# A change to a kernel

A Trainium2 kernel in raw Bass. Each change is traced through the code before it is run; then its result is given, and at the end why.

## The inputs

From the reference program:

~~~python
kernel_name = 'mk_gnn_resnorm_d1_gnn_r8_0c3a28'
_drawn_inputs = setup_inputs
def setup_inputs(seed: int=0):
    np.random.seed(seed)
    _w = jnp.asarray
    def _rec_inputs():
        import jax
        import jax.numpy as jnp
        _gk = jax.random.key(seed)
        x = -0.000202 + 1 * jax.random.normal(jax.random.fold_in(_gk, 1), (12500, 128), jnp.float32)
        src = jax.random.randint(jax.random.fold_in(_gk, 2), (200000,), 0, 12500, jnp.int32)
        dst = jnp.minimum((12500 * jax.random.uniform(jax.random.fold_in(_gk, 3), (200000,)) ** 2.0).astype(jnp.int32), 99999)
        _o = jnp.argsort(dst, stable=True)
        src = src[_o]
        dst = dst[_o]
        edge_attr_128 = 7.68618e-05 + 1.00005 * jax.random.normal(jax.random.fold_in(_gk, 11), (200000, 128), jnp.float32)
        return (x, src, dst, edge_attr_128)
    x, src, dst, edge_attr_128 = _rec_inputs()
    def _L0_gnn_setup():
        import jax, jax.numpy as jnp
        import numpy as np
        HIDDEN = 128
        HEADS = 8
        HEAD_DIM = HIDDEN // HEADS
        N_NODES = 6250
        N_EDGES = 62500
        key = jax.random.key(seed)
        ks = jax.random.split(key, 12)
        s = 1.0 / np.sqrt(HIDDEN)
        inp = {'edge_state': jax.random.normal(ks[0], (N_NODES, HIDDEN), jnp.float32), 'lg_edge_index': jax.random.randint(ks[1], (2, N_EDGES), 0, N_NODES, jnp.int64), 'angle_emb': jax.random.normal(ks[2], (N_EDGES, HIDDEN), jnp.float32), 'Wq': jax.random.normal(ks[3], (HIDDEN, HIDDEN), jnp.float32) * s, 'bq': jnp.zeros((HIDDEN,), jnp.float32), 'Wk': jax.random.normal(ks[4], (HIDDEN, HIDDEN), jnp.float32) * s, 'bk': jnp.zeros((HIDDEN,), jnp.float32), 'Wv': jax.random.normal(ks[5], (HIDDEN, HIDDEN), jnp.float32) * s, 'bv': jnp.zeros((HIDDEN,), jnp.float32), 'We': jax.random.normal(ks[6], (HIDDEN, HIDDEN), jnp.float32) * s, 'Wskip': jax.random.normal(ks[7], (HIDDEN, HIDDEN), jnp.float32) * s, 'bskip': jnp.zeros((HIDDEN,), jnp.float32), 'Wbeta': jax.random.normal(ks[8], (3 * HIDDEN, 1), jnp.float32) * s, 'ln_gamma': jnp.ones((HIDDEN,), jnp.float32), 'ln_beta': jnp.zeros((HIDDEN,), jnp.float32)}
        return inp
    _L0_gnn_all = _L0_gnn_setup()
    _L0_gnn_in = {k: v for k, v in _L0_gnn_all.items() if k in ('Wq', 'bq', 'Wk', 'bk', 'Wv', 'bv', 'We', 'Wskip', 'bskip', 'Wbeta', 'ln_gamma', 'ln_beta')}
    del _L0_gnn_all
    return {'x': x, 'src': src, 'dst': dst, 'edge_attr_128': edge_attr_128, 'L0_gnn_Wq': _L0_gnn_in['Wq'], 'L0_gnn_bq': _L0_gnn_in['bq'], 'L0_gnn_Wk': _L0_gnn_in['Wk'], 'L0_gnn_bk': _L0_gnn_in['bk'], 'L0_gnn_Wv': _L0_gnn_in['Wv'], 'L0_gnn_bv': _L0_gnn_in['bv'], 'L0_gnn_We': _L0_gnn_in['We'], 'L0_gnn_Wskip': _L0_gnn_in['Wskip'], 'L0_gnn_bskip': _L0_gnn_in['bskip'], 'L0_gnn_Wbeta': _L0_gnn_in['Wbeta'], 'L0_gnn_ln_gamma': _L0_gnn_in['ln_gamma'], 'L0_gnn_ln_beta': _L0_gnn_in['ln_beta']}
def setup_inputs(seed=0):
    import zlib
    import numpy as np
    out = dict(_drawn_inputs(seed))
    spreads = {'L0_gnn_bq': (0.0, 0.386),
     'L0_gnn_bk': (0.0, 0.8),
     'L0_gnn_bv': (0.0, 0.1),
     'L0_gnn_bskip': (0.0, 0.1),
     'L0_gnn_ln_gamma': (1.0, 0.2),
     'L0_gnn_ln_beta': (0.0, 0.1)}
    factors = {}
    for name, (base, spread) in spreads.items():
        noise = np.random.default_rng([zlib.crc32(name.encode()), seed]).standard_normal(out[name].shape)
        drawn = base * np.exp(spread * noise) if base else spread * noise
        out[name] = jnp.asarray(drawn.astype(out[name].dtype))
    for name, factor in factors.items():
        out[name] = (out[name] * factor).astype(out[name].dtype)
    return out
~~~

## The kernel

This version passes the check below. Parts that the changes do not touch are left out, as marked.

~~~python
import math
from contextlib import ExitStack
import concourse.bass as bass
from concourse import mybir
F32 = mybir.dt.float32
BF16 = mybir.dt.bfloat16
I32 = mybir.dt.int32
ALU = mybir.AluOpType
ACT = mybir.ActivationFunctionType
AX_X = mybir.AxisListType.X
RMAX = bass.bass_isa.ReduceOp.max
P = 128
H = 8
D = 16
C = H * D
N_NODES = 12500
N_EDGES = 200000
TILES_G = 4
EDGES_G = TILES_G * P
TILES_Q = 2 * TILES_G
PAIRS = 2 * -(-N_EDGES // (4 * EDGES_G))
GROUPS = 2 * PAIRS
TILES = GROUPS * TILES_G
EDGES = TILES * P
BLOCKS = 99
ROWS = BLOCKS * P
# ... lines 27 to 29 left out
FP = PAIRS // 2
FK = GROUPS // FP
# ... lines 32 to 83 left out
def build(nc, xT, x, eaT, srcT, dstT, dst, edgeT, w, out):
    ctx = ExitStack()
    with ctx:
        def sb(name, shape, dt=F32):
            return ctx.enter_context(nc.sbuf_tensor(name, shape, dt))
        def ps(name, shape):
            return ctx.enter_context(nc.psum_tensor(name, shape, F32))
        def sem(name):
            return ctx.enter_context(nc.semaphore(name))
        kv_tab = nc.dram_tensor("kv_tab", (ROWS, 2 * C), F32).ap()
# ... lines 94 to 105 left out
        wt = wt_ps[:, 0:2 * TILES_Q * H].rearrange("p (a t h) -> p a t h", a=4, t=TILES_G)
# ... lines 107 to 116 left out
        gamma = sb("gamma", [P, 1])
        beta_ln = sb("beta_ln", [P, 1])
        ident = sb("ident", [P, P])
        ones_f = sb("ones_f", [1, P])
        iota_n = sb("iota_n", [P, P])
        iota_pn = sb("iota_pn", [P, P])
        part_id = sb("part_id", [P, 1])
        zeros = sb("zeros", [P, ZERO_W])
        xt_buf = sb("xt_buf", [P, TSLOTS, TB * P])
        tab_buf = sb("tab_buf", [P, TSLOTS, TB, 2 * C])
        bq_row = sb("bq_row", [1, C])
        src_all = sb("src_all", [P, TILES], I32)
        dst_all = sb("dst_all", [P, TILES], I32)
        neg_rel = sb("neg_rel", [P, TILES])
        first = sb("first", [1, GROUPS])
        first_b = sb("first_b", [P, GROUPS])
        rel_rows = sb("rel_rows", [PAIRS // 2, 2 * PAIR], BF16)
        bad = sb("bad", [P, 4])
        bad_all = sb("bad_all", [P, 1])
        flag = sb("flag", [P, 1], I32)
        lows = sb("lows", [P, PAIRS])
# ... lines 138 to 143 stand in the diff
        hot_ne = sb("hot_ne", [P, 4, EDGES_G])
        dist_en = sb("dist_en", [P, 2, TILES_G, P], BF16)
        hot_en = sb("hot_en", [P, 4, TILES_G, P])
        kve = sb("kve", [P, 4, TILES_G, 2, C])
        prod = sb("prod", [P, 2, EDGES_G])
        logit = sb("logit", [P, TILES * H])
        top = sb("top", [P, 2])
        neg_pair = sb("neg_pair", [1, 1])
        neg_max = sb("neg_max", [1, 2])
        used_b = sb("used_b", [P, PAIRS])
        neg_end = sb("neg_end", [P, 1])
        wv = sb("wv", [P, 4, TILES_G, AC])
        sums = sb("sums", [P, 4, AC])
        ends = sb("ends", [P, 2])
        edge_i = sb("edge_i", [FP, 4, FK], I32)
        edge_f = sb("edge_f", [FP, 4, FK])
        highs = sb("highs", [FP, FK])
        gaps = sb("gaps", [FP, 3, FK])
        unit_end = sb("unit_end", [FP, 1])
        again = sb("again", [FP, FK])
        put_i = sb("put_i", [FP, FK], I32)
        pair_id = sb("pair_id", [FP, PAIRS])
        own = sb("own", [FP, 2, PAIRS])
        own_junk = sb("own_junk", [FP, 2, PAIRS])
        alike = sb("alike", [FP, FK, GROUPS])
        lower = sb("lower", [FP, FK, GROUPS])
        negs = sb("negs", [FP, 2 + FK])
        scales = sb("scales", [FP, 2 + FK])
        firsts = prod[0:FP, :, :].rearrange("p s e -> p (s e)")[:, 0:FK * AC].rearrange("p (k c) -> p k c", k=FK)
        base = kv[0:FP, 0, :, :].rearrange("p t c -> p (t c)")[:, 0:FK * AC].rearrange("p (k c) -> p k c", k=FK)
        g_kve = kve[:, 2, 0, :, :]
        g_kv = kv[:, 0, 0, :]
        g_q = kv[:, 0, 1, 0:C]
# ... lines 177 to 183 left out
        g_own = kve[:, 0, :, :, :].rearrange("p t a c -> p (t a) c")
        g_peers = kve[:, 1, :, :, :].rearrange("p t a c -> p (t a) c")
# ... lines 186 to 188 left out
        g_low = kve[:, 3, :, :, :].rearrange("p t a c -> p (t a c)")[:, 0:BLOCKS * H]
# ... lines 190 to 232 left out
        spot_x = kv[0:FP, 1, :, :].rearrange("p t c -> p (t c)")[:, 0:FK * C].rearrange("p (k c) -> p k c", k=FK)
        h_sum = wv[:, 0, 0, :]
        h_xt = ea[:, 0, 0:P]
        h_xr = kv[:, 0, 0, 0:CG]
        h_mix = kv[:, 1, 0, 0:C]
        h_bent = kv[:, 2, 0, 0:P]
        h_row = kv[:, 3, 0, 0:C]
        h_junk = kv[:, 0, 1, 0:C]
        h_rz = kv[:, 0, 2, 0:H]
        h_gate = kv[:, 1, 2, 0:8]
        h_bn = kv[:, 2, 2, 0:6]
        h_mv = kv[:, 3, 2, 0:2]
        h_var = kv[:, 3, 3, 0:4]
# ... lines 246 to 250 left out
        zeros_ok = sem("zeros_ok")
        ident_ok = sem("ident_ok")
        row_cast = sem("row_cast")
        gate_ok = sem("gate_ok")
        bq_ok = sem("bq_ok")
        w_ok = sem("w_ok")
        xt_ld = [sem(f"xt_ld{s}") for s in range(TSLOTS)]
        tab_mm = sem("tab_mm")
        tab_ev = sem("tab_ev")
        tab_st = [sem(f"tab_st{s}") for s in range(TSLOTS)]
        zero_st = sem("zero_st")
        setup = sem("setup")
        first_mm = sem("first_mm")
        rel_st = sem("rel_st")
        bad_ok = sem("bad_ok")
        flag_ok = sem("flag_ok")
        low_ok = sem("low_ok")
        lows_ok = sem("lows_ok")
        wide_steps = sem("wide_steps")
        spread_ok = sem("spread_ok")
        wide_ok = sem("wide_ok")
        ea_ld = [sem(f"ea_ld{p}") for p in range(2)]
        row_ld = [sem(f"row_ld{p}") for p in range(2)]
        qw_ld = [sem(f"qw_ld{p}") for p in range(2)]
        kv_ld = [sem(f"kv_ld{s}") for s in range(4)]
        e_ok = sem("e_ok")
        q_ok = sem("q_ok")
        topT_ok = sem("topT_ok")
        maxb_ok = sem("maxb_ok")
        sum_ok = sem("sum_ok")
        hotne_ok = sem("hotne_ok")
        disten_ok = sem("disten_ok")
        negm_ok = sem("negm_ok")
        exp_ok = sem("exp_ok")
        denom_ok = sem("denom_ok")
        rowid_ok = sem("rowid_ok")
        sums_ok = sem("sums_ok")
        kve_ok = sem("kve_ok")
        prod_ok = sem("prod_ok")
        logit_ok = sem("logit_ok")
        top_ok = sem("top_ok")
        negp_ok = sem("negp_ok")
        max_ok = sem("max_ok")
        hoten_ok = sem("hoten_ok")
        wv_ok = sem("wv_ok")
        rows_st = [sem(f"rows_st{p}") for p in range(2)]
        load_free = sem("load_free")
        edge_ld = sem("edge_ld")
        gap_ok = sem("gap_ok")
        again_ok = sem("again_ok")
        put_ok = sem("put_ok")
        mask_ok = sem("mask_ok")
        lower_ok = sem("lower_ok")
        end_ok = sem("end_ok")
        negs_ok = sem("negs_ok")
        scales_ok = sem("scales_ok")
        firsts_ld = sem("firsts_ld")
        firsts_ok = sem("firsts_ok")
        base_ld = sem("base_ld")
        fix_mm = sem("fix_mm")
        fix_ok = sem("fix_ok")
        fix_st = sem("fix_st")
        sums_st = sem("sums_st")
        rows_ld = [sem(f"rows_ld{p}") for p in range(2)]
        rows_out = [sem(f"rows_out{p}") for p in range(4)]
        spot_ld = sem("spot_ld")
        spot_mm = sem("spot_mm")
        spot_ev = sem("spot_ev")
        spot_out = sem("spot_out")
        xr_mm = sem("xr_mm")
        turn_mm = sem("turn_mm")
        back_mm = sem("back_mm")
        xr_ev = sem("xr_ev")
        gexp_ok = sem("gexp_ok")
        keep_ok = sem("keep_ok")
        unit_ok = sem("unit_ok")
        bend_ok = sem("bend_ok")
        row_ev = sem("row_ev")
# ... lines 329 to 360 left out
        g_get = [sem(f"g_get{k}") for k in range(4)]
        g_go = sem("g_go")
        g_pe = sem("g_pe")
        g_dve = sem("g_dve")
        g_act = sem("g_act")
        store_free = sem("store_free")
        wskip_ok = sem("wskip_ok")
        stats_in = sem("stats_in")
        block = ctx.enter_context(nc.Block())
        kv_rows = kv_tab.rearrange("(r p b) c -> p r (b c)", p=P, b=TB)
        ahead_rows = q_tab[0:Q_AHEAD * UW, :].rearrange("(r p b) c -> p r (b c)", p=P, b=TB)
        sum_rows = sum_tab.rearrange("(b p) c -> p b c", p=P)
        out_rows = out.rearrange("(b p) c -> p b c", p=P)
        dst_line = dst.rearrange("(one e) -> one e", one=1)
        later_rows = sum_tab[1:ROWS, :]
        sum_zero = sum_tab.rearrange("(p j) c -> p (j c)", p=P)
        rounds = PAIRS // ROUND
        tab_banks = [e_ps[0], e_ps[1], q_ps[0], q_ps[1], sum_ps[0], sum_ps[1]]
        G_OWN, G_EXP, G_WV, G_DVE = 4, 18, 20, 23
        H_DVE, H_ACT, H_PE = 14, 10, 3
        at, ready = plan()
        build = query_plan()
# ... lines 383 to 388 stand in the diff
            return at[stage].get(t, [])
        def height(u):
            return P if u < UNITS else FP
        def q_blocks(r):
            return min(2, BLOCKS - 2 * r)
        def q_rows(r):
            b = q_blocks(r)
            return q_tab[r * UW:r * UW + b * P, :].rearrange("(p b) c -> p b c", b=b)
        def unit_sums(u):
            return u_sum[:, u % 4, :, :] if u < UNITS else base[:, 2 * (u - UNITS):2 * (u - UNITS) + 2, :]
        xr_to = sum_ps[0][:, AC:AC + 2 * CG].rearrange("p (k c) -> p k c", k=2)
        turn_to = sum_ps[1][:, AC:AC + UW].rearrange("p (k c) -> p k c", k=2)
        spot_to = e_ps[0][:, 0:FK * FP].rearrange("p (k c) -> p k c", k=FK)
        late_to = e_ps[1][:, 0:UW].rearrange("p (k c) -> p k c", k=2)
        back_step = {u: t for t, us in at["back"].items() for u in us}
        def back_to(u):
            return late_to if back_step[u] >= PAIRS + 2 else turn_to
        @block.sync
        def _(sp):
            for k, name in enumerate(("Wk", "Wv", "Wq")):
                sp.dma_start(w_kvq[:, k * C:(k + 1) * C], w[name]).then_inc(kvq_ld, 16)
            for k, name in enumerate(("bk", "bv", "bq")):
# ... lines 411 to 442 left out
                if r >= Q_AHEAD + 4:
                    sp.wait_ge(qrow_mm, r - Q_AHEAD - 3)
                n = q_blocks(r) * P
                sp.dma_start(xq[:, r % 4, 0:n], xT[:, r * UW:r * UW + n]).then_inc(xq_ld[r % 4], 16)
            def store_queries(r):
                sp.wait_ge(qrow_ev, r - Q_AHEAD + 1)
                sp.dma_start(q_rows(r), q_made[:, r % 4, 0:q_blocks(r), :]).then_inc(qrow_st[r % 4], 16)
            def queries_landed(r):
                sp.wait_ge(qrow_st[r % 4], 16 * len(range(r, Q_AHEAD - 1, -4)))
            def window(g):
                return sp.value_load(dst_all[0:1, g * TILES_G:g * TILES_G + 1], min_val=0, max_val=N_NODES)
            def load_edges(q):
                if q >= 2:
                    sp.wait_ge(e_ok, 2 * q - 2)
                sp.dma_start(ea[:, q % 2, :], eaT[:, q * PAIR:(q + 1) * PAIR]).then_inc(ea_ld[q % 2], 16)
            def load_row(q):
                if q >= 2:
                    sp.wait_ge(hotne_ok, 2 * q - 2)
                sp.dma_start(row_b[:, q % 2, :], rel_row[:, q * PAIR:(q + 1) * PAIR].to_broadcast([P, PAIR])
                             ).then_inc(row_ld[q % 2], 16)
            def load_queries(q):
                nodes = [window(2 * q + u) for u in range(2)]
                if q >= 2:
                    sp.wait_ge(q_ok, 2 * q - 2)
                    sp.sem_inc(load_free, 1)
                for u in range(2):
                    sp.dma_start(q_win[:, 2 * (q % 2) + u, :], q_tab[bass.ds(nodes[u], P), :]
                                 ).then_inc(qw_ld[q % 2], 16)
            def store(g):
                w0 = window(g)
                if g:
                    sp.wait_ge(sums_st, 16 * g)
                else:
                    sp.wait_ge(zero_st, 32)
                sp.sem_inc(store_free, 1)
                sp.wait_ge(sums_ok, g + 1)
                sp.dma_start(later_rows[bass.ds(w0, KEPT), :], sums[1:1 + KEPT, g % 4, :]).then_inc(sums_st, 16)
            def store_first(q):
                par = q % 2
                sp.dma_start(first_tab[2 * q:2 * q + 2, :].rearrange("(one u) c -> one u c", one=1),
                             sums[0:1, 2 * par:2 * par + 2, :]).then_inc(rows_st[par], 16)
            def load_firsts():
                for p in range(2):
                    sp.wait_ge(rows_st[p], 16 * (PAIRS // 2))
                sp.dma_start(firsts[:, :, :], first_tab.rearrange("(p k) c -> p k c", k=FK)).then_inc(firsts_ld, 16)
            def load_unit(u):
                sp.wait_ge(sums_st, 16 * ready[u])
                if u >= 4:
                    sp.wait_ge(mix_ok, u - 3)
# ... lines 492 to 513 left out
            with sp.If(grouped):
# ... lines 515 to 547 left out
                sp.wait_ge(spot_out, 16 * FK)
# ... lines 549 to 563 left out
            with sp.If(general):
# ... lines 565 to 568 left out
                def tile_load(t):
                    sp.dma_start(g_ea, eaT[:, bass.ds(t * P, P)]).then_inc(g_ld, 16)
                    sp.dma_start(g_dst, dst_line[:, bass.ds(t * P, P)].to_broadcast([P, P])).then_inc(g_ld, 16)
# ... lines 572 to 579 left out
                with sp.Fori(0, OUT_BLOCKS) as b:
# ... lines 581 to 583 left out
                    sp.sem_inc(store_free, 1)
                    sp.dma_start(out[bass.ds(b * P, P), :], h_row).then_inc(h_st, 16)
                    sp.wait_ge(h_st, 16 * b + 16)
                    sp.sem_inc(store_free, 1)
        @block.gpsimd
        def _(pool):
            pool.memset(zeros[:, :], 0.0).then_inc(zeros_ok, 1)
            pool.iota(iota_pn[:, :], [[-1, P]], base=0, channel_multiplier=1,
                      allow_small_or_imprecise_dtypes=True).then_inc(iota_ok, 1)
            pool.iota(iota_n[:, :], [[1, P]], base=0, channel_multiplier=0,
                      allow_small_or_imprecise_dtypes=True).then_inc(iota_ok, 1)
            pool.iota(part_id[:, :], [[0, 1]], base=0, channel_multiplier=1,
                      allow_small_or_imprecise_dtypes=True).then_inc(iota_ok, 1)
            pool.iota(pair_id[:, :], [[1, PAIRS]], base=0, channel_multiplier=-2,
                      allow_small_or_imprecise_dtypes=True).then_inc(iota_ok, 1)
            pool.wait_ge(setup, 9)
            pool.partition_all_reduce(bad_all[:, :], bad[:, 3:4], P, RMAX).then_inc(bad_ok, 1)
            pool.wait_ge(flag_ok, 1)
            grouped = pool.value_load(flag[0:1, 0:1], min_val=0, max_val=1)
            for r in range(TSLOTS):
                pool.wait_ge(tab_st[r], 16 * len(range(r, TAB_ROUNDS, TSLOTS)))
            def gather(q):
                par = q % 2
                for u in range(2):
# ... lines 608 to 619 stand in the diff
                pool.wait_ge(ix_ld, 16)
                for q in range(PAIRS):
                    gather(q)
                pool.wait_ge(kve_ok, kve_count(GROUPS - 3))
                for k in range(FK):
                    pool.indirect_dma_start(
                        out=spot_x[:, k, :], out_offset=None, in_=x[:, :],
                        in_offset=bass.IndirectOffsetOnAxis(ap=edge_i[:, 0, k:k + 1], axis=0),
                    ).then_inc(spot_ld, 16)
                pool.wait_ge(sums_st, 16 * GROUPS)
                for k in range(FK):
                    pool.indirect_dma_start(
                        out=base[:, k, :], out_offset=None, in_=sum_tab[:, :],
                        in_offset=bass.IndirectOffsetOnAxis(ap=edge_i[:, 0, k:k + 1], axis=0),
                    ).then_inc(base_ld, 16)
            pool.wait_ge(wide_steps, 2)
            pool.partition_all_reduce(spread[:, 2:4], spread[:, 0:2], P, RMAX).then_inc(spread_ok, 1)
            with pool.If(grouped):
                pool.wait_ge(put_ok, 1)
                for p in range(4):
                    pool.wait_ge(rows_out[p], 16 * ((UNITS + 3 - p) // 4))
                for k in range(FK):
                    u = UNITS + k // 2
                    if k % 2 == 0:
                        pool.wait_ge(norm_ok, u + 1)
                    pool.indirect_dma_start(
                        out=out[:, :], out_offset=bass.IndirectOffsetOnAxis(ap=put_i[:, k:k + 1], axis=0),
                        in_=u_row[0:FP, u % 4, k % 2, :], in_offset=None, bounds_check=OUT_BLOCKS * P - 1, oob_is_err=False,
# ... lines 648 to 650 left out
            with pool.If(general):
                def tile_rows(t):
                    pool.sem_inc(g_go, 1)
# ... lines 654 to 656 left out
                    pool.sem_inc(g_go, 1)
                    for k, (to, table, col) in enumerate(((g_kv, kv_tab, 0), (g_q, q_tab, 1), (g_old, sum_tab, 1),
                                                          (g_old_max[:, :], max_tab, 1))):
                        pool.indirect_dma_start(
                            out=to, out_offset=None, in_=table[:, :],
# ... lines 662 to 664 left out
                    pool.sem_inc(g_go, 1)
                    for k, (table, of) in enumerate(((sum_tab, g_new), (max_tab, g_max[:, :]))):
                        pool.indirect_dma_start(
                            out=table[:, :], out_offset=bass.IndirectOffsetOnAxis(ap=g_put[:, :], axis=0),
# ... lines 669 to 681 left out
        def _(pe):
# ... lines 683 to 704 left out
            def edge_part(q, par, u, i, first_use):
# ... lines 706 to 708 left out
                if not first_use:
                    pe.wait_ge(kve_ok, kve_count(g - 2))
                for t in range(TILES_G):
                    mm = pe.matmul(e_ps[u][:, t * P:(t + 1) * P],
                                   ea[:, par, (u * TILES_G + t) * P:(u * TILES_G + t + 1) * P], we[:, :],
                                   start=True, stop=True)
                mm.then_inc(e_ok, 1)
            def q_spread(q, par, u, i, first_use):
# ... lines 717 to 722 left out
                for t in range(TILES_G):
# ... lines 724 to 776 left out
            def turn_back(u, t):
# ... lines 778 to 780 left out
                if back_step[u] >= PAIRS + 2:
                    pe.wait_ge(kve_ok, kve_count(GROUPS - 1))
# ... lines 783 to 788 left out
            def node_sums(q, par, u, first_use=False):
# ... lines 790 to 816 left out
                for t in range(TILES_G):
                    mm = pe.matmul(sum_ps[u][:, 0:AC], hot_en[:, s, t, :], wv[:, s, t, :], start=(t == 0),
                                   stop=(t == TILES_G - 1))
# ... lines 820 to 834 left out
            with pe.If(grouped):
# ... lines 836 to 857 left out
                def fix_sums():
                    pe.wait_ge(mask_ok, 2 * FK + 2)
                    pe.wait_ge(prod_ok, GROUPS)
                    pe.wait_ge(firsts_ok, 2)
                    for k in range(FK):
                        for m in range(FK):
                            mm = pe.matmul(q_ps[k // 2][0:FP, (k % 2) * AC:(k % 2 + 1) * AC], alike[:, m, k:GROUPS:FK],
                                           firsts[:, m, :], start=(m == 0), stop=(m == FK - 1))
                        mm.then_inc(fix_mm, 1)
                def spot_turn():
                    pe.wait_ge(spot_ld, 16 * FK)
                    pe.wait_ge(kve_ok, kve_count(GROUPS - 1))
                    for k in range(FK):
                        mm = pe.transpose(spot_to[:, k, :], spot_x[:, k, :], ident[0:FP, 0:FP])
# ... lines 872 to 911 left out
        def _(act):
# ... lines 913 to 918 left out
            def edge_distance(q, u, first_use=False):
# ... lines 920 to 922 left out
                for t in range(TILES_G):
                    last = act.activation(dist_en[:, u, t, :], iota_n[:, :], ACT.Abs,
                                          bias=neg_rel[:, bass.ds(g * TILES_G + t, 1)])
# ... lines 926 to 1033 left out
            def spot_out_of_bank():
                act.wait_ge(spot_mm, 1)
                for v in range(2):
                    u = UNITS + v
                    act.wait_ge(back_mm, u - 7)
                    act.copy(u_xt[:, u % 8, :, 0:FP], spot_to[:, 2 * v:2 * v + 2, :]).then_inc(spot_ev, 1)
            def step(q, par, i, first=None):
# ... lines 1041 to 1051 left out
                if first == 0:
                    act.wait_ge(maxb_ok, 1)
                    act.copy(used_b[:, 0:LAG + 1], neg_ps.to_broadcast([P, LAG + 1])).then_inc(negm_ok, 1)
                weights(q, par, q - LAG + 1 if first is None else 1, first is None or first >= 2)
                edge_one_hot(q, par, 1, first is None or first >= 2)
            with act.If(grouped):
# ... lines 1058 to 1064 left out
                def end_scales():
# ... lines 1066 to 1069 left out
                    act.activation(scales[:, :], negs[:, :], ACT.Exp, scale=-1.0, bias=neg_end[0:FP, :]
# ... lines 1071 to 1116 left out
        def _(dve):
# ... lines 1118 to 1120 left out
            dve.tensor_scalar(ident[:, :], iota_pn[:, :], 0.0, None, ALU.is_equal).then_inc(ident_ok, 1)
# ... lines 1122 to 1125 left out
            def table_rows(r):
                if r >= TSLOTS:
                    dve.wait_ge(tab_st[r % TSLOTS], 16 * (r // TSLOTS))
                for b in range(TB):
                    bank = tab_banks[r % 2 * TB + b]
                    dve.wait_ge(tab_mm, r * TB + b + 1)
                    if r < Q_ROUNDS:
                        dve.tensor_tensor(q_ahead[:, r, b, :], bank[:, 2 * C:3 * C], b_kvq[:, 2 * C:3 * C], ALU.add)
                    dve.tensor_tensor(tab_buf[:, r % TSLOTS, b, :], bank[:, 0:2 * C], b_kvq[:, 0:2 * C], ALU.add
# ... lines 1135 to 1138 left out
            dve.tensor_copy(first[:, :], dst_all[0:1, 0:TILES:TILES_G]).then_inc(setup, 1)
# ... lines 1140 to 1148 left out
            dve.tensor_tensor(rel_rows[:, :].rearrange("p (g e) -> p g e", e=EDGES_G), rows4,
                              rows4[:, :, 0:1].to_broadcast([PAIRS // 2, 4, EDGES_G]),
                              ALU.subtract).then_inc(row_cast, 1)
            for r in range(6, 9):
                table_rows(r)
            rel3 = neg_rel[:, :].rearrange("p (g t) -> p g t", t=TILES_G)
            dve.tensor_tensor(rel3, first_b[:, :].unsqueeze(2).to_broadcast([P, GROUPS, TILES_G]), rel3,
                              ALU.subtract).then_inc(setup, 1)
            dve.memset(bad[:, 2:3], -1.0).then_inc(setup, 1)
            table_rows(9)
            dve.tensor_reduce(highs[:, :], dst_rows_f.rearrange("p (g e) -> p g e", e=EDGES_G), AX_X, ALU.max
                              ).then_inc(setup, 1)
            dve.wait_ge(edge_ld, 16)
            dve.tensor_copy(edge_f[:, :, :], edge_i[:, :, :]).then_inc(gap_ok, 1)
            dve.wait_ge(iota_ok, 4)
            dve.tensor_scalar(unit_end[:, :], part_id[0:FP, :], float(UW), float(UW - 1), ALU.mult, ALU.add).then_inc(gap_ok, 1)
            table_rows(10)
            table_rows(11)
            dve.wait_ge(setup, 7)
            dve.tensor_reduce(bad[:, 0:1], neg_rel[:, :], AX_X, ALU.max).then_inc(low_ok, 1)
            dve.wait_ge(gap_ok, 2)
            dve.tensor_tensor(gaps[:, 2, :], unit_end[:, :].to_broadcast([FP, FK]), edge_f[:, 3, :], ALU.subtract
                              ).then_inc(gap_ok, 1)
            dve.tensor_tensor(gaps[:, 0, :], highs[:, :], edge_f[:, 1, :], ALU.subtract).then_inc(gap_ok, 1)
            dve.scalar_tensor_tensor(gaps[:, 1, :], edge_f[:, 0, :], float(-KEPT), edge_f[:, 2, :], ALU.add, ALU.subtract
                                     ).then_inc(gap_ok, 1)
            dve.tensor_tensor(again[:, :], edge_f[:, 2, :], edge_f[:, 0, :], ALU.is_equal).then_inc(again_ok, 1)
            table_rows(12)
            table_rows(13)
            dve.wait_ge(gap_ok, 5)
            dve.tensor_reduce(bad[0:FP, 2:3], gaps[:, :, :].rearrange("p a k -> p (a k)"), AX_X, ALU.max).then_inc(low_ok, 1)
            dve.wait_ge(again_ok, 1)
            dve.scalar_tensor_tensor(put_i[:, :], again[:, :], float(ROWS), edge_f[:, 0, :], ALU.mult, ALU.add
                                     ).then_inc(put_ok, 1)
            table_rows(14)
            dve.tensor_reduce(bad[:, 1:2], neg_rel[:, :], AX_X, ALU.min, negate=True).then_inc(low_ok, 1)
            dve.wait_ge(low_ok, 3)
            dve.tensor_scalar(bad[:, 1:2], bad[:, 1:2], float(-KEPT), None, ALU.add).then_inc(setup, 1)
            dve.wait_ge(setup, 8)
            dve.tensor_reduce(bad[:, 3:4], bad[:, 0:3], AX_X, ALU.max).then_inc(setup, 1)
            for r in range(15, TAB_ROUNDS):
                table_rows(r)
            dve.memset(eps_b[:, :], EPS).then_inc(eps_ok, 1)
            dve.wait_ge(w_ld, 16 * W_DMAS)
            dve.tensor_tensor(w_out[:, :], wbeta[:, 0, :], wbeta[:, 2, :], ALU.add).then_inc(gate_ok, 1)
            dve.tensor_tensor(w_skip[:, :], wbeta[:, 2, :], wbeta[:, 1, :], ALU.subtract).then_inc(gate_ok, 1)
            dve.wait_ge(gate_ok, 2)
            dve.tensor_tensor_reduce(skip_junk[:, :], wskip[:, 0:C], w_skip[:, :], 1.0, 0.0, ALU.mult, ALU.add,
                                     wskip[:, C:CG]).then_inc(wskip_ok, 1)
            dve.tensor_copy(skip_row[:, 0:C], bskip[0:1, :])
            dve.wait_ge(wskip_ok, 1)
            dve.tensor_tensor_reduce(skip_junk[0:1, :], bskip[0:1, :], w_skip[0:1, :], 1.0, 0.0, ALU.mult, ALU.add,
                                     skip_row[:, C:CG]).then_inc(wskip_ok, 1)
            dve.tensor_copy(bq_row[:, :], b_kvq[0:1, 2 * C:3 * C]).then_inc(bqrow_ok, 1)
            dve.wait_ge(ident_ok, 1)
            dve.tensor_scalar(ident2, ident[:, :], 2.0, None, ALU.mult).then_inc(ident2_ok, 1)
            dve.wait_ge(bad_ok, 1)
            dve.tensor_scalar(flag[:, :], bad_all[:, :], 0.0, None, ALU.is_le).then_inc(flag_ok, 1)
            dve.wait_ge(flag_ok, 1)
            grouped = dve.value_load(flag[0:1, 0:1], min_val=0, max_val=1)
            def keys_values(q, par, u, i, reuse):
                g = 2 * q + u
                s = 2 * par + u
                dve.wait_ge(kv_ld[s], 16 * TILES_G * (i + 1))
                dve.wait_ge(e_ok, g + 1)
# ... lines 1214 to 1222 stand in the diff
                dve.wait_ge(q_ok, g + 1)
                dve.wait_ge(kve_ok, kve_count(g))
                if not (first_use and par == 0):
                    dve.wait_ge(logit_ok, g - 1)
                dve.tensor_tensor(prod[:, u, :].rearrange("p (t c) -> p t c", c=C),
                                  q_ps[u][:, :].rearrange("p (t c) -> p t c", c=C),
                                  kve[:, s, :, 0, :], ALU.mult).then_inc(prod_ok, 1)
            def logits(q, par, u):
                g = 2 * q + u
                dve.wait_ge(prod_ok, g + 1)
                if q >= ROUND:
                    dve.wait_ge(denom_ok, q - ROUND + 1)
                dve.tensor_reduce(ring[:, q % ROUND, u * (TILES_G * H):(u + 1) * (TILES_G * H)],
                                  prod[:, u, :].rearrange("p (h d) -> p h d", d=D), AX_X, ALU.add).then_inc(logit_ok, 1)
            def pair_top(q, par, reuse=True):
                dve.wait_ge(logit_ok, 2 * q + 2)
                if reuse:
                    dve.wait_ge(topT_ok, q - 1)
                dve.tensor_reduce(top[:, par:par + 1], ring[:, q % ROUND, :], AX_X,
                                  ALU.max).then_inc(top_ok, 1)
                dve.tensor_reduce(lows[:, bass.ds(q, 1)], ring[:, q % ROUND, :], AX_X,
# ... lines 1244 to 1253 left out
            def weighted(q, par, u, reuse):
# ... lines 1255 to 1259 left out
                dve.tensor_tensor(wv[:, s, :, 0:C].rearrange("p t (h d) -> p t h d", d=D),
                                  kve[:, s, :, 1, :].rearrange("p t (h d) -> p t h d", d=D),
                                  wt[:, s, :, :].unsqueeze(3).to_broadcast([P, TILES_G, H, D]),
                                  ALU.mult).then_inc(wv_ok, 1)
            def node_one_hot(q, par, u, i, reuse=True):
# ... lines 1265 to 1269 left out
                dve.tensor_tensor(hot_ne[:, 2 * par + u, :], row_b[:, par, u * EDGES_G:(u + 1) * EDGES_G],
                                  row_id.to_broadcast([P, EDGES_G]), ALU.is_equal).then_inc(hotne_ok, 1)
            def attention(u):
# ... lines 1273 to 1276 left out
                else:
                    dve.wait_ge(fix_ok, FK)
# ... lines 1279 to 1283 left out
                dve.tensor_tensor(by_head, by_head, u_rz[0:m, u % 8, :, :].unsqueeze(3).to_broadcast([m, 2, H, D]),
# ... lines 1285 to 1288 left out
                for k in range(2):
                    last = dve.tensor_tensor_reduce(u_junk[0:m, k, :], rows[0:m, k, 0:C], w_out[0:m, :], 1.0, 0.0, ALU.mult,
                                                    ALU.add, u_gate[0:m, 0, u % 8, k:k + 1])
                last.then_inc(score_ok, 1)
            def gate(u):
                m = height(u)
                dve.wait_ge(gexp_ok, u + 1)
                dve.tensor_scalar(u_gate[0:m, 2, u % 8, :], u_gate[0:m, 1, u % 8, :], 1.0, None, ALU.add).then_inc(gden_ok, 1)
# ... lines 1297 to 1299 left out
                dve.tensor_scalar(u_gate[0:m, 4, u % 8, :], u_gate[0:m, 3, u % 8, :], -1.0, 1.0, ALU.mult, ALU.add
# ... lines 1301 to 1317 left out
            def mix(u):
# ... lines 1319 to 1322 left out
                for k in range(2):
                    last = dve.scalar_tensor_tensor(u_mix[0:m, u % 3, k, :], u_xr[0:m, u % 3, k, 0:C],
                                                    u_gate[0:m, 3, u % 8, k:k + 1], unit_sums(u)[0:m, k, 0:C],
                                                    ALU.mult, ALU.add)
# ... lines 1327 to 1364 left out
            with dve.If(grouped):
                dve.tensor_copy(row_id, part_id[:, :]).then_inc(rowid_ok, 1)
                dve.wait_ge(rowid_ok, 1)
                for k in range(FK):
                    dve.tensor_scalar(alike[:, k, :], first_b[0:FP, :], edge_f[:, 0, k:k + 1], None, ALU.is_equal
                                      ).then_inc(mask_ok, 1)
                    dve.tensor_scalar(lower[:, k, :], first_b[0:FP, :], edge_f[:, 0, k:k + 1], BIG, ALU.is_ge,
                                      ALU.mult).then_inc(mask_ok, 1)
                for c in range(2):
                    dve.tensor_scalar(own[:, c, :], pair_id[:, :], float(c), None, ALU.is_equal).then_inc(mask_ok, 1)
                for q in range(2):
                    for u in range(2):
                        node_one_hot(q, q, u, 0, False)
                for q in range(ROUND):
                    step(q, q % 2, q // 2, q)
                for i in range(1, rounds - 1):
                    for k in range(ROUND):
                        step(ROUND * i + k, k % 2, (ROUND // 2) * i + k // 2)
                for q in range(PAIRS - ROUND, PAIRS):
                    step(q, q % 2, q // 2, ahead=q + 2 < PAIRS)
                pair_max(PAIRS - 2, 0, PAIRS - LAG)
                pair_max(PAIRS - 1, 1, PAIRS - LAG)
                def own_scales():
                    dve.wait_ge(mask_ok, 2 * FK + 2)
                    dve.wait_ge(negm_ok, PAIRS - LAG)
                    by_pair = lower[:, :, :].rearrange("p k (j u) -> p k j u", u=2)
                    dve.tensor_tensor(by_pair, by_pair, used_b[0:FP, :].unsqueeze(1).unsqueeze(3).to_broadcast(
                        [FP, FK, PAIRS, 2]), ALU.add).then_inc(lower_ok, 1)
                    for c in range(2):
                        dve.tensor_tensor_reduce(own_junk[:, c, :], own[:, c, :], used_b[0:FP, :], 1.0, 0.0, ALU.mult,
                                                 ALU.add, negs[:, c:c + 1]).then_inc(negs_ok, 1)
                    dve.wait_ge(lower_ok, 1)
                    dve.tensor_reduce(negs[:, 2:2 + FK], lower[:, :, :], AX_X, ALU.min).then_inc(negs_ok, 1)
                    dve.wait_ge(lows_ok, PAIRS)
                    dve.tensor_reduce(spread[:, 1:2], lows[:, :], AX_X, ALU.max).then_inc(wide_steps, 1)
                def scale_firsts():
                    dve.wait_ge(scales_ok, 1)
                    dve.wait_ge(firsts_ld, 16)
                    for c in range(2):
                        dve.tensor_scalar(firsts[:, 2 * c:2 * c + 2, :], firsts[:, 2 * c:2 * c + 2, :], scales[:, c:c + 1],
                                          None, ALU.mult).then_inc(firsts_ok, 1)
                    dve.wait_ge(end_ok, 1)
                    dve.tensor_scalar(spread[:, 0:1], neg_end[:, :], -1.0, None, ALU.mult).then_inc(wide_steps, 1)
                def fix_base():
                    dve.wait_ge(base_ld, 16 * FK)
                    for k in range(FK):
                        dve.wait_ge(fix_mm, k + 1 if k % 2 else k + 2)
                        dve.scalar_tensor_tensor(base[:, k, :], base[:, k, :], scales[:, 2 + k:3 + k],
                                                 q_ps[k // 2][0:FP, (k % 2) * AC:(k % 2 + 1) * AC], ALU.mult, ALU.add
                                                 ).then_inc(fix_ok, 1)
                for t in range(PAIRS, STEPS):
                    if t == PAIRS + 1:
                        own_scales()
                    if t == SPOT_STEP - 1:
                        scale_firsts()
                    if t == SPOT_STEP:
                        fix_base()
# ... lines 1422 to 1425 left out
            dve.tensor_tensor(spread[:, 0:1], spread[:, 2:3], spread[:, 3:4], ALU.add).then_inc(wide_steps, 1)
            dve.wait_ge(wide_steps, 3)
            dve.tensor_scalar(wide[:, :], spread[:, 0:1], RANGE, 0.0, ALU.is_le, ALU.is_equal).then_inc(wide_ok, 1)
            dve.wait_ge(wide_ok, 1)
            general = dve.value_load(wide[0:1, 0:1], min_val=0, max_val=1)
            def general_tile(t):
# ... lines 1432 to 1440 left out
                link(dve.tensor_tensor(g_kve, g_kv.rearrange("p (a c) -> p a c", a=2),
                                       e_ps[0][:, 0:C].unsqueeze(1).to_broadcast([P, 2, C]), ALU.add))
                link(dve.tensor_tensor(g_prod, g_kve[:, 0, :], g_q, ALU.mult))
                link(dve.tensor_reduce(g_logit[:, :], g_prod.rearrange("p (h d) -> p h d", d=D), AX_X, ALU.add))
                link(dve.tensor_copy(g_own, g_logit[:, :].unsqueeze(2).to_broadcast([P, H, P])))
# ... lines 1446 to 1448 left out
                link(dve.tensor_scalar(g_same, g_dst_f, g_node[:, 0:1], None, ALU.is_equal))
                link(dve.tensor_scalar(g_apart, g_same, -1.0, BIG, ALU.add, ALU.mult))
                link(dve.scalar_tensor_tensor(g_before, iota_pn[:, :], 0.0, g_same, ALU.is_gt, ALU.mult))
                link(dve.tensor_reduce(g_node[:, 1:2], g_before, AX_X, ALU.max))
                link(dve.tensor_scalar(g_put[:, :], g_node[:, 1:2], float(ROWS), g_node[:, 0:1], ALU.mult, ALU.add))
                dve.wait_ge(g_pe, 3 * t + 2)
                link(dve.tensor_tensor(g_peers[:, 0:4, :], q_ps[0][:, :].rearrange("p (h e) -> p h e", e=P),
                                       g_same.unsqueeze(1).to_broadcast([P, 4, P]), ALU.mult))
                link(dve.tensor_tensor(g_peers[:, 4:H, :], q_ps[1][:, :].rearrange("p (h e) -> p h e", e=P),
                                       g_same.unsqueeze(1).to_broadcast([P, 4, P]), ALU.mult))
                link(dve.tensor_tensor(g_peers, g_peers, g_apart.unsqueeze(1).to_broadcast([P, H, P]), ALU.add))
# ... lines 1460 to 1466 left out
                link(dve.tensor_tensor(g_wv[:, 0:C].rearrange("p (h d) -> p h d", d=D),
                                       g_kve[:, 1, :].rearrange("p (h d) -> p h d", d=D),
                                       g_exp[:, 0, :].unsqueeze(2).to_broadcast([P, H, D]), ALU.mult))
                assert done[0] == G_WV
                link(dve.tensor_tensor(g_old[:, 0:C].rearrange("p (h d) -> p h d", d=D),
                                       g_old[:, 0:C].rearrange("p (h d) -> p h d", d=D),
                                       g_exp[:, 1, :].unsqueeze(2).to_broadcast([P, H, D]), ALU.mult))
                link(dve.tensor_tensor(g_old[:, C:AC], g_old[:, C:AC], g_exp[:, 1, :], ALU.mult))
                dve.wait_ge(g_pe, 3 * t + 3)
                link(dve.tensor_tensor(g_new, sum_ps[0][:, 0:AC], g_old, ALU.add))
                assert done[0] == G_DVE
            with dve.If(general):
# ... lines 1479 to 1481 left out
                with dve.Fori(0, OUT_BLOCKS) as b:
# ... lines 1483 to 1489 left out
                    tied(dve.tensor_tensor(by_head, by_head, h_rz.unsqueeze(2).to_broadcast([P, H, D]), ALU.mult), 3)
                    tied(dve.tensor_tensor_reduce(h_junk, h_sum[:, 0:C], w_out[:, :], 1.0, 0.0, ALU.mult, ALU.add,
                                                  h_gate[:, 0:1]), 4)
                    dve.wait_ge(h_act, H_ACT * b + 2)
                    tied(dve.tensor_scalar(h_gate[:, 2:3], h_gate[:, 1:2], 1.0, None, ALU.add), 5)
                    tied(dve.reciprocal(h_gate[:, 3:4], h_gate[:, 2:3]), 6)
                    tied(dve.tensor_scalar(h_gate[:, 4:5], h_gate[:, 3:4], -1.0, 1.0, ALU.mult, ALU.add), 7)
                    dve.wait_ge(h_act, H_ACT * b + 3)
                    tied(dve.scalar_tensor_tensor(h_mix, h_xr[:, 0:C], h_gate[:, 3:4], h_sum[:, 0:C], ALU.mult, ALU.add), 8)
                    tied(dve.bn_stats(h_bn, h_mix), 9)
                    dve.sem_inc(stats_in, 1)
# ... lines 1501 to 1505 left out
                    dve.sem_inc(stats_in, 1)
# ... lines 1507 to 1510 left out
def kernel(**inputs):
# ... lines 1512 to 1524 left out
    for u, groups in enumerate(plan()[1]):
        if groups < GROUPS:
            stored[u * FK] = first[groups]
    edges = np.stack([first, np.append(first[1:], 2 * ROWS), np.append(-1, first[:-1]), stored]).astype(np.int32)
    arrays = {
# ... lines 1530 to 1532 left out
        "dst": dst, "edgeT": np.ascontiguousarray(edges.reshape(4, FP, FK).transpose(1, 0, 2)),
# ... lines 1534 to 1545 left out
~~~

## The check

Each version is built for the chip and then run in the instruction-level simulator with its race detector on. The run must end, and the outputs must be finite and agree with the reference within bounds. A version can fail by a data race, a semaphore race, a deadlock, NaN or inf, wrong values, a read of memory that it has not written, or a refusal by the build. The simulator fills memory that was never written with NaN and refuses most reads of bytes that still belong to an earlier tile.

## Change 1, to the kernel above

~~~diff
--- before.py
+++ after.py
@@ -138,6 +138,7 @@
         spread = sb("spread", [P, 4])
         wide = sb("wide", [P, 1], I32)
         kv = sb("kv", [P, 4, TILES_G, 2 * C])
+        kv_spare = sb("kv_spare", [P, 2 * C])
         ea = sb("ea", [P, 2, 2 * EDGES_G])
         row_b = sb("row_b", [P, 2, 2 * EDGES_G], BF16)
         q_win = sb("q_win", [P, 4, C])
@@ -383,6 +384,8 @@
         SPOT_STEP = [t for t, us in at["xr"].items() if UNITS in us][0]
         def kve_head(q):
             return 3 * q + 1
+        def head_rows(q):
+            return kv_spare[:, :] if q % 3 == 2 else kv[:, 2 * (q % 3), 0, :]
         def kve_count(g):
             return 3 * (g // 2) + 2 + g % 2
         def due(stage, t):
@@ -608,12 +611,14 @@
                     s = 2 * par + u
                     for t in range(TILES_G):
                         if q >= 2 and u == 0 and t == 0:
-                            pool.wait_ge(kve_ok, kve_head(q - 2))
+                            pool.wait_ge(e_ok, 2 * (q - 2) + 1)
+                            if q >= 3:
+                                pool.wait_ge(kve_ok, kve_head(q - 3))
                         elif q >= 2 and t == 1 - u:
                             pool.wait_ge(kve_ok, kve_count(2 * q + u - 4))
                         tile = (2 * q + u) * TILES_G + t
                         pool.indirect_dma_start(
-                            out=kv[:, s, t, :], out_offset=None, in_=kv_tab[:, :],
+                            out=head_rows(q) if u == t == 0 else kv[:, s, t, :], out_offset=None, in_=kv_tab[:, :],
                             in_offset=bass.IndirectOffsetOnAxis(ap=src_all[:, tile:tile + 1], axis=0),
                         ).then_inc(kv_ld[s], 16)
             with pool.If(grouped):
@@ -1214,9 +1219,13 @@
                 if reuse:
                     dve.wait_ge(wv_ok, g - 3)
                 e4 = e_ps[u][:, :].rearrange("p (t c) -> p t c", c=C).unsqueeze(2)
-                for a, b in ((0, 1), (1, TILES_G)) if u == 0 else ((0, TILES_G),):
-                    dve.tensor_tensor(kve[:, s, a:b, :, :], kv[:, s, a:b, :].rearrange("p t (a c) -> p t a c", a=2),
-                                      e4[:, a:b, :, :].to_broadcast([P, b - a, 2, C]), ALU.add).then_inc(kve_ok, 1)
+                if u == 0:
+                    dve.tensor_tensor(kve[:, s, 0, :, :], head_rows(q).rearrange("p (a c) -> p a c", a=2),
+                                      e4[:, 0, :, :].to_broadcast([P, 2, C]), ALU.add).then_inc(kve_ok, 1)
+                a = 1 - u
+                dve.tensor_tensor(kve[:, s, a:TILES_G, :, :],
+                                  kv[:, s, a:TILES_G, :].rearrange("p t (a c) -> p t a c", a=2),
+                                  e4[:, a:TILES_G, :, :].to_broadcast([P, TILES_G - a, 2, C]), ALU.add).then_inc(kve_ok, 1)
             def products(q, par, u, first_use):
                 g = 2 * q + u
                 s = 2 * par + u
~~~

### Trace

1. The diff in order.
 - A new SBUF tensor `kv_spare`, [P, 2*C] F32, 1,024 bytes a partition.
 - A new helper `head_rows(q)`: `kv[:, 0, 0, :]` for q%3==0, `kv[:, 2, 0, :]` for q%3==1, `kv_spare` for q%3==2.
 - In `gather`, the wait before tile (u=0, t=0) turns from `kve_ok >= kve_head(q-2)` into `e_ok >= 2*(q-2)+1`, plus `kve_ok >= kve_head(q-3)` from q=3.
 - The same gather's destination becomes `head_rows(q)`. Its semaphore stays `kv_ld[s]`, s = 2*par.
 - In `keys_values`, the head add reads `head_rows(q)`; the rest reads `kv[:, s, a:TILES_G]` with a = 1-u.

2. Space and names. The growth is 1 KiB and many allocations are left out, so no total can be formed. `kv_spare` is written in full (256 columns, 128 partitions) by the q=2 gather before DVE reads it for pair 2. `head_rows` takes a Python integer: `for q in range(PAIRS)` on pool, and unrolled `range` loops on DVE. It resolves at trace time on both sides.

3. Shapes of the new adds. `e4` is [P, 4, 1, C], so `e4[:, 0, :, :]` is [P, 1, C] and broadcasts to [P, 2, C]. The output `kve[:, s, 0, :, :]` is [P, 2, C], and `head_rows(q)` rearranged gives [P, 2, C]. For u=0 the second add covers tiles 1..3, for u=1 tiles 0..3. There is one PSUM input, one SBUF input and an SBUF output, which is legal on VectorE.

4. Count of `kve_ok`. For u=0 there are two increments, for u=1 one, so three a pair as before. Pair 0: head 1 = `kve_head(0)`, rest 2 = `kve_count(0)`, group 1 gives 3 = `kve_count(1)`. The constants still match.

5. Could the head slot be overwritten too early? q=3 writes `kv[:, 0, 0]`, last read by pair 0's head add; the wait is `kve_head(0)` = 1, that add's own increment. q=4 writes `kv[:, 2, 0]`, read by pair 1, wait `kve_head(1)` = 4. q=5 writes `kv_spare`, read by pair 2, wait 7. Middle trip q=100 (100%3=1) writes `kv[:, 2, 0]`, used last by pair 97, wait 3*97+1 = 292. With PAIRS = 2*98 = 196, the last trip q=195 (195%3=0) reuses pair 192's slot and waits 577. Do the other tiles of slots 0 and 2 overlap a head? They are t=1..3 only, so they are disjoint. Three-deep storage of the head bytes is sound.

6. Tiles 1..3 and u=1. For u=0 the wait at t==1 is `kve_count(2q-4)`, the rest-add of group 2(q-2), which read `kv[:, s, 1:4]`. For u=1 the wait at t==0 is `kve_count(2q-3)`. Both still guard their bytes. Under `If(grouped)` the late aliases are `base` on `kv` slot 0 and `spot_x` on slot 1. `spot_x` waits for `kve_count(GROUPS-3)`; its slot 1 holds group 389's rows and no head lives there. `base` waits for every `sums_st`, after all heads were consumed. The aliases in lines 190 to 232 are left out and not judged.

7. Does the new `e_ok` wait deadlock? `edge_part` of group 2(q-2) needs `kve_ok >= kve_count(2(q-2)-2)`, pair q-3's group, whose gathers were issued long before. The lines before it are left out, but nothing printed makes PE wait for pair q's gather at that point. No cycle shows.

8. What else did the old wait guard? The semaphore `kv_ld[s]`, shared by pairs q-2 and q. DVE for pair q-2 executes `dve.wait_ge(kv_ld[s], 16 * TILES_G * (i + 1))` and only then `dve.wait_ge(e_ok, g + 1)` and the head add, which increments `kve_ok` to `kve_head(q-2)`. In the old code, a head gather of q could not be issued until that `kv_ld` wait had been passed. Is this still so?

9. Take q=2. Pool issues pair 0 (four gathers on `kv_ld[0]`, four on `kv_ld[1]`), then pair 1 on `kv_ld[2]` and `kv_ld[3]` with no wait, then waits for `e_ok >= 1`. `e_ok` reaches 1 when PE finishes `edge_part` of group 0. Its printed lines read `ea` and `we`, nothing gathered, and a matmul there has no need of `kv`. DVE may meanwhile stand at `kv_ld[0] >= 64` with, say, only tiles 0 to 2 of pair 0 fully landed, giving 48. Pool then issues pair 2's head gather, which increments the same `kv_ld[0]` by 16. The sum can reach 64 with tile 3 of pair 0 not landed.

10. Does any other wait order this? From q=3 on, the strongest pool wait passed before the head of q is pair q-1's u=1 one, `kve_count(2(q-1)+1-4)` = 3q-6, all of pair q-3. `kve_head(q-2)` is 3q-5, one more, so it is not implied. The new `kve_head(q-3)` = 3q-8 is weaker still. `e_ok >= 2q-3` comes from PE; its printed wait is `kve_count(g-2)` = 3q-7 for g = 2(q-2). Lines 706 to 708 are left out, but the values named do not involve `kv_ld` of pair q-2. Trip q=100: pair 98's `kv_ld[0]` wait on DVE is for 64*50 = 3200, pool is known to have seen `kve_ok` 294, and the head of 98 makes 295. The exposure is the same.

11. Does queue order help, since all gathers leave from pool? The Trainium skill's DMA page says that DMAs on the same queue or engine are not ordered in completion, that nothing orders them across the 16 engines, and that two DMAs in flight sharing one semaphore let a later one's early engine completions fill the earlier one's count. On SWDGE all 16 engines post +1. Hence the wait for 64 can be met by different increments. Issue order closes nothing.

12. Consequence. First comes a semaphore race at `kv_ld[0]` from q=2, and at `kv_ld[2]` from q=3. Behind it stands a possible data race: the add over `kv[:, s, 1:4]` may read rows still being gathered. Both stem from one unordered increment; the ambiguous wait is the earlier object, since the read's order rests wholly on it.

13. Weighing. Slots, shapes, `kve_ok` counts and head reuse hold. The replacement of `kve_head(q-2)` by `e_ok` leaves `kv_ld[s]` increments of pair q unordered with DVE's wait for pair q-2. A race detector should object regardless of actual timing, at pair 2's head gather. The forecast is a semaphore race; the remaining chance is that the detector treats gathers of one queue as landing in order.

Verdict before the run: it fails with a semaphore race (chance of passing: 14 in 100).

### Result

The version failed with a semaphore race.

~~~text
SemaphoreRace: DVE (I-41712) waits for semaphore $138 kv_ld0 >= 64, which can be met by Pool (I-15432) (incremented it to 16), Pool (I-15435) (incremented it to 32), Pool (I-15438) (incremented it to 48), Pool (I-15441) (incremented it to 64) and also by Pool (I-15435) (incremented it to 32), Pool (I-15438) (incremented it to 48), Pool (I-15441) (incremented it to 64), Pool (I-15481) (incremented it to 80): on hardware the wait may pass after either.
~~~

## Trying a fix

Step 9 found it: I-15432 to I-15441 are pair 0's four gathers, and I-15481 is pair 2's head. The second set omits I-15432, not tile 3. A Pool wait for pair q-2's landings orders the head after the counted increments, without another semaphore or the old wait on DVE's add.

~~~diff
--- before.py
+++ after.py
@@ -613,4 +613,5 @@
                         if q >= 2 and u == 0 and t == 0:
                             pool.wait_ge(e_ok, 2 * (q - 2) + 1)
+                            pool.wait_ge(kv_ld[s], 16 * TILES_G * (q // 2))
                             if q >= 3:
                                 pool.wait_ge(kve_ok, kve_head(q - 3))
~~~

For q=2 and q=3 the new wait is for 64, for q=4 it is for 128: every earlier gather on that semaphore. The head then follows all the increments that DVE's wait counts, and tiles 1 to 3 keep their `kve_count` wait. Those earlier gathers are already issued, so no cycle arises. No space or semaphore is added. A left-out alias of `kv` that meets the rotated head slots is the remaining risk. Chance of passing: 86 in 100.

The patched version passed the check.

The run confirms that the patched version passes; the patched version was not run on a chip. The patch cures the fault: the head's increment now comes after every increment that DVE's wait counts, and the three head slots stay. It gives up the overlap of pair q's head gather with group 2(q-2)'s rows still landing. The pass does not show whether the kept `e_ok` wait is needed.

## Why change 1 failed

For a wait for at least a count, an uncounted increment is safe if it is ordered after that wait or after the increments that the wait counted. Before the change, `kve_head(q - 2)` gave the first order, since that increment follows DVE's `kv_ld` wait. Change 1 leaves pair 2's head gather with neither order, as the message reports. The Trainium skill's DMA page gives the ground: a later DMA on a shared semaphore can fill an earlier one's count. A chip could read unlanded rows.

The trace in hindsight. The forecast was right. Steps 8 to 11 decided it and hold: the old wait's second role, the fifth increment at q=2, the bounds 3q-6 against 3q-5, and unordered DMA completion. Step 9's example leaves out tile 3, while the message's second set leaves out tile 0, so the head rows themselves may be the unlanded ones; step 12 named only `kv[:, s, 1:4]`. In the patched version both adds stand behind a count that only group 2q's own four landings can complete. The result settles step 13's doubt: the checker does not take gathers issued from one queue as landing in order.

To carry over. When a wait before a DMA is relaxed because its destination gained another buffer, check that the DMA's completion semaphore gained the same depth. If it did not, the DMA's increment must still be ordered, by this wait or another, after the consumer's previous wait on that semaphore or after the landings which that wait counts.
